# A change to a kernel

A Trainium2 kernel in Tile for eight cores. Each change is traced through the code before it is run; then its result is given, and at the end why.

## The inputs

From the reference program:

~~~python
kernel_name = 'mk_seq_preln_d1_jaxref_r8_9f2772'
_drawn_inputs = setup_float32
def setup_float32(seed: int=0):
    np.random.seed(seed)
    _w = jnp.asarray
    def _L0_attn_setup():
        import jax, jax.numpy as jnp
        import numpy as np
        NUM_HEADS = 1
        LN_EPS = 1e-05
        key = jax.random.key(0)
        ks = jax.random.split(key, 4)
        B, L, D = (8, 512, 128)
        x = jax.random.normal(ks[0], (B, L, D), dtype=jnp.float32)
        qkv_w = jax.random.normal(ks[1], (3 * D, D), dtype=jnp.float32) * np.float32(np.sqrt(1.0 / D))
        qkv_b = jnp.zeros((3 * D,), dtype=jnp.float32)
        proj_w = jax.random.normal(ks[2], (D, D), dtype=jnp.float32) * np.float32(np.sqrt(1.0 / D))
        proj_b = jnp.zeros((D,), dtype=jnp.float32)
        return {'x': x, 'norm_w': jnp.ones((D,), dtype=jnp.float32), 'norm_b': jnp.zeros((D,), dtype=jnp.float32), 'qkv_w': qkv_w, 'qkv_b': qkv_b, 'proj_w': proj_w, 'proj_b': proj_b}
    _L0_attn_in = _L0_attn_setup()
    def _L0_ffn_setup():
        import jax, jax.numpy as jnp
        import numpy as np
        E, D, F = (8, 128, 512)
        B, S = (4, 256)
        def _layernorm(x, g, b, eps=1e-05):
            mu = jnp.mean(x, axis=-1, keepdims=True)
            var = jnp.var(x, axis=-1, keepdims=True)
            return (x - mu) * jax.lax.rsqrt(var + eps) * g + b
        key = jax.random.key(0)
        ks = jax.random.split(key, 5)
        return {'input_features': jax.random.normal(ks[0], (B, S, D), jnp.float32), 'centroids': jax.random.normal(ks[1], (E, D), jnp.float32) * 0.1, 'ln_g': jnp.ones((E, D), jnp.float32), 'ln_b': jnp.zeros((E, D), jnp.float32), 'w1': jax.random.normal(ks[2], (E, F, D), jnp.float32) * (1.0 / np.sqrt(D).astype(np.float32)), 'b1': jnp.zeros((E, F), jnp.float32), 'w2': jax.random.normal(ks[3], (E, D, F), jnp.float32) * (1.0 / np.sqrt(F).astype(np.float32)), 'b2': jnp.zeros((E, D), jnp.float32)}
    _L0_ffn_in = _L0_ffn_setup()
    _d = {'L0_attn_x': _L0_attn_in['x'], 'L0_attn_norm_w': _L0_attn_in['norm_w'], 'L0_attn_norm_b': _L0_attn_in['norm_b'], 'L0_attn_qkv_w': _L0_attn_in['qkv_w'], 'L0_attn_qkv_b': _L0_attn_in['qkv_b'], 'L0_attn_proj_w': _L0_attn_in['proj_w'], 'L0_attn_proj_b': _L0_attn_in['proj_b'], 'L0_ffn_centroids': _L0_ffn_in['centroids'], 'L0_ffn_ln_g': _L0_ffn_in['ln_g'], 'L0_ffn_ln_b': _L0_ffn_in['ln_b'], 'L0_ffn_w1': _L0_ffn_in['w1'], 'L0_ffn_b1': _L0_ffn_in['b1'], 'L0_ffn_w2': _L0_ffn_in['w2'], 'L0_ffn_b2': _L0_ffn_in['b2']}
    _x0 = _d['L0_attn_x']
    _d['L0_attn_x'] = jax.random.normal(jax.random.fold_in(jax.random.key(0), 1), (16, 256, 128), dtype=_x0.dtype)
    del _x0
    return _d
def setup_float32(seed=0):
    import zlib
    import numpy as np
    out = dict(_drawn_inputs(seed))
    spreads = {'L0_attn_norm_w': (1.0, 0.2),
     'L0_attn_norm_b': (0.0, 0.1),
     'L0_attn_qkv_b': (0.0, 0.1),
     'L0_attn_proj_b': (0.0, 0.1),
     'L0_ffn_ln_g': (1.0, 0.2),
     'L0_ffn_ln_b': (0.0, 0.41),
     'L0_ffn_b1': (0.0, 0.422),
     'L0_ffn_b2': (0.0, 0.305)}
    factors = {}
    for name, (base, spread) in spreads.items():
        noise = np.random.default_rng([zlib.crc32(name.encode()), seed]).standard_normal(out[name].shape)
        drawn = base * np.exp(spread * noise) if base else spread * noise
        out[name] = jnp.asarray(drawn.astype(out[name].dtype))
    for name, factor in factors.items():
        out[name] = (out[name] * factor).astype(out[name].dtype)
    return out
def setup_inputs():
    return {k: jnp.asarray(v).astype(jnp.bfloat16) for k, v in setup_float32(0).items()}
~~~

## The kernel

This version passes the check below.

~~~python
import math
import concourse.bass as bass
from concourse import mybir
from concourse.libnrt import PhysicalAddress
from concourse.replica_groups import get_dma_mask_from_physical, logical_to_physical_core_id
FP32 = mybir.dt.float32
BF16 = mybir.dt.bfloat16
FP16 = mybir.dt.float16
I16 = mybir.dt.int16
I32 = mybir.dt.int32
ACTF = mybir.ActivationFunctionType
ALU = mybir.AluOpType
AX = mybir.AxisListType
EPS = 1e-5
CAP = 64
ALLAX = ("core_a", "core_b", "hbm")
def input_shard_spec():
    return {
        "L0_attn_x": (ALLAX, None, None),
        "L0_ffn_ln_g": (ALLAX, None),
        "L0_ffn_ln_b": (ALLAX, None),
        "L0_ffn_w1": (ALLAX, None, None),
        "L0_ffn_b1": (ALLAX, None),
        "L0_ffn_w2": (ALLAX, None, None),
    }
def bf16(v):
    m, e = math.frexp(v)
    return math.ldexp(round(m * 256), e - 8)
def kernel(tc, ins, outs):
    nc = tc.nc
    out = outs[0]
    groups = [list(range(8))]
    x = ins["L0_attn_x"]
    ET = mybir.EngineType
    with (
        tc.sbuf_pool(name="sb", bufs=1) as sb,
        tc.psum_pool(name="ps", bufs=7) as ps,
        tc.psum_pool(name="psd", bufs=1) as psd,
        tc.manual_schedule(engines={ET.PE, ET.Activation, ET.DVE, ET.Pool}),
    ):
        def T(shape, dt, name):
            return sb.tile(shape, dt, name=name)
        def PS(dt=FP32):
            n = 512 if dt == FP32 else 1024
            return ps.tile([128, n], dt, name="ps", tag="ps")
        mm = nc.tensor.matmul
        tr = nc.tensor.transpose
        V, A, G = nc.vector, nc.scalar, nc.gpsimd
        xb = T([128, 4, 128], BF16, "xb")
        nc.sync.dma_start(
            out=xb[:].rearrange("p (n j) d -> p n j d", j=2),
            in_=x[:, :, :].rearrange("n (p j) d -> p n j d", j=2),
        )
        warm = T([128, 1], FP32, "warm")
        V.memset(warm[:], 1.0)
        A.activation(out=warm[:], in_=warm[:], func=ACTF.Exp)
        wqkv = T([128, 3, 128], BF16, "wqkv")
        A.dma_start(out=wqkv[:], in_=ins["L0_attn_qkv_w"][:, :].rearrange("(c p) d -> p c d", p=128))
        def zeros(eng, t):
            eng.memset(t.bitcast(FP32), 0.0)
        def col(name, src, eng):
            t = T([128, 1], BF16, name)
            eng.dma_start(out=t[:], in_=src.rearrange("(p o) -> p o", o=1))
            return t
        def row0(name, src, n, eng):
            t = T([128, n], BF16, name)
            zeros(V, t[:])
            eng.dma_start(out=t[0:1, :], in_=src)
            return t
        nwc = col("nwc", ins["L0_attn_norm_w"][:], nc.sync)
        w1s = T([128, 4, 128], BF16, "w1s")
        A.dma_start(out=w1s[:], in_=ins["L0_ffn_w1"][0, :, :].rearrange("(p c) d -> p c d", c=4))
        nbc = col("nbc", ins["L0_attn_norm_b"][:], nc.sync)
        bqp = row0("bqp", ins["L0_attn_qkv_b"][:].rearrange("(o f) -> o f", o=1), 384, nc.sync)
        b1p = row0("b1p", ins["L0_ffn_b1"][:, :], 512, nc.sync)
        c8 = T([128, 128], BF16, "c8")
        zeros(V, c8[:])
        nc.sync.dma_start(out=c8[0:8, :], in_=ins["L0_ffn_centroids"][:, :])
        wp = T([128, 128], BF16, "wp")
        nc.sync.dma_start(out=wp[:], in_=ins["L0_attn_proj_w"][:, :])
        pbc = col("pbc", ins["L0_attn_proj_b"][:], nc.sync)
        w2s = T([128, 512], BF16, "w2s")
        nc.sync.dma_start(out=w2s[:], in_=ins["L0_ffn_w2"][0, :, :])
        b2q = T([128, 4, 128], BF16, "b2q")
        zeros(V, b2q[:])
        for i in range(4):
            nc.sync.dma_start(out=b2q[8 * i:8 * i + 8, i, :], in_=ins["L0_ffn_b2"][:, :])
        b2p = T([128, 1024], BF16, "b2p")
        ohT = T([128, 128], BF16, "ohT")
        ohs = T([128, 128], BF16, "ohs")
        ident = T([128, 128], BF16, "ident")
        zeros(G, ident[:])
        G.affine_select(out=ident[:], in_=ident[:], compare_op=ALU.not_equal, fill=1.0, base=0,
                        pattern=[[-1, 128]], channel_multiplier=1)
        idm = T([128, 128], FP16, "idm")
        zeros(G, idm[:])
        G.affine_select(out=idm[:], in_=idm[:], compare_op=ALU.not_equal, fill=1.0, base=-1,
                        pattern=[[-1, 128]], channel_multiplier=1)
        G.memset(idm[0:1, 0:127], -1.0)
        gc = col("gc", ins["L0_ffn_ln_g"][0, :], nc.gpsimd)
        lbc = col("lbc", ins["L0_ffn_ln_b"][0, :], nc.gpsimd)
        ones = T([128, 128], BF16, "ones")
        V.memset(ones[:], 1.0)
        e0 = T([128, 128], BF16, "e0")
        zeros(V, e0[:])
        V.memset(e0[0:1, :], 1.0)
        e127 = T([128, 128], BF16, "e127")
        zeros(V, e127[:])
        V.memset(e127[0:1, 127:128], 1.0)
        z = T([128, 4, 130], FP16, "z")
        V.memset(z[:, :, 128:129], 1.0)
        z2 = T([128, 4, 130], BF16, "z2")
        EPS2 = EPS * EPS / (1.0 + EPS)
        mcap = T([128, 1], FP32, "mcap")
        V.memset(mcap[:], -float(CAP))
        epc = T([128, 1], BF16, "epc")
        root = (128 * EPS2) ** 0.5
        hi = bf16(root)
        V.memset(epc[:], 0.0)
        V.memset(epc[0:1, :], hi)
        V.memset(epc[32:33, :], bf16(root - hi))
        ex = T([128, 4, 1], FP32, "ex")
        V.memset(ex[:], -0.5)
        exh = T([128, 4, 1], FP32, "exh")
        V.memset(exh[:], 0.5)
        bpt = T([128, 128], FP16, "bpt")
        zeros(V, bpt[:])
        icm = T([128, 137], FP16, "icm")
        V.memset(icm[:, 136:137], 1.0 / 128)
        id16 = T([128, 128], FP16, "id16")
        utri = T([128, 128], BF16, "utri")
        off = T([128, 32], BF16, "off")
        iop = T([128, 4], FP32, "iop")
        iot = T([128, 8 * CAP], I16, "iot")
        G.iota(iot[:], pattern=[[1, 8 * CAP]], base=0, channel_multiplier=0)
        scr = psd.tile([128, 512], FP32, name="scr", tag="scr")
        def keep_busy(k):
            for _ in range(k):
                mm(scr[:, 0:128], ident[:], ident[:], start=True, stop=True)
        def power(out, in0, eps, exponent, name, eng=G):
            t = T(list(in0.shape), FP32, name)
            eng.tensor_scalar(out=t[:], in0=in0, scalar1=eps, scalar2=None, op0=ALU.add)
            G.tensor_tensor(out=out, in0=t[:], in1=exponent, op=ALU.pow)
        keep_busy(20)
        st = T([128, 4, 6], FP32, "st")
        mv = T([128, 4, 2], FP32, "mv")
        s12 = T([128, 4, 1], FP32, "s12")
        r12 = T([128, 4, 1], FP32, "r12")
        r1 = T([128, 4, 1], FP32, "r1")
        nwf = T([128, 2], FP32, "nwf")
        ba = T([128, 128], FP16, "ba")
        be = T([128, 128], BF16, "be")
        rho = T([128, 4, 1], FP32, "rho")
        def half(n):
            return slice(2 * n, 2 * n + 2)
        def norm(i):
            V.tensor_scalar(out=z[:, i, 0:128], in0=xb[:, i, :], scalar1=mv[:, i, 0:1],
                            scalar2=r12[:, i, :], op0=ALU.subtract, op1=ALU.mult)
        def stats(i):
            V.bn_stats(out=st[:, i, :], in_=xb[:, i, :])
        def aggr(i):
            V.bn_aggr(out=mv[:, i, :], in_=st[:, i, :])
        def rstd(n):
            power(r12[:, half(n), :], mv[:, half(n), 1:2], EPS2, ex[:, half(n), :], f"vr{n}", V)
        stats(0)
        stats(1)
        aggr(0)
        aggr(1)
        V.tensor_copy(out=id16[:], in_=ident[:])
        rstd(0)
        stats(2)
        stats(3)
        V.tensor_copy(out=nwf[:, 0:1], in_=nwc[:])
        aggr(2)
        aggr(3)
        V.tensor_scalar(out=ba[:, 0:127], in0=idm[:, 0:127], scalar1=nwf[:, 0:1], scalar2=None, op0=ALU.mult)
        rstd(1)
        V.tensor_copy(out=ba[:, 127:128], in_=nbc[:])
        norm(0)
        norm(1)
        V.tensor_scalar(out=icm[:, 0:128], in0=id16[:], scalar1=-1.0 / 128, scalar2=None, op0=ALU.add)
        V.tensor_copy(out=nwf[:, 1:2], in_=gc[:])
        power(r1[:], mv[:, :, 1:2], EPS, ex[:], "v1", V)
        V.tensor_copy(out=be[:, 127:128], in_=lbc[:])
        V.tensor_scalar(out=be[:, 0:127], in0=idm[:, 0:127], scalar1=nwf[:, 1:2], scalar2=None, op0=ALU.mult)
        norm(2)
        norm(3)
        pt = PS(BF16)
        for c in range(3):
            tr(pt[:, c * 128:(c + 1) * 128], wqkv[:, c, :], ident[:])
        wT = T([128, 384], FP16, "wT")
        A.copy(out=wT[:], in_=pt[:, 0:384])
        keep_busy(3)
        pt1 = PS(BF16)
        for c in range(4):
            tr(pt1[:, c * 128:(c + 1) * 128], w1s[:, c, :], ident[:])
        w1T = T([128, 512], BF16, "w1T")
        pq = PS()
        mm(pq[:, 0:256], e127[:], bqp[:, 0:256], start=True, stop=False)
        mm(pq[:, 0:256], ba[:], wT[:, 0:256], start=False, stop=True)
        wqk = T([128, 256], FP16, "wqk")
        wv = T([128, 128], FP16, "wv")
        g = T([128, 2, 128], FP16, "g")
        t1 = T([128, 2, 128], FP16, "t1")
        nmx = T([128, 2], FP32, "nmx")
        pr = T([128, 2, 128], FP16, "pr")
        sm = T([128, 2], FP32, "sm")
        wsend = T([128, 2, 512], BF16, "wsend")
        dg = T([128, 4, 128], FP16, "dg")
        zT = T([128, 512], FP16, "zT")
        wpa = T([128, 138], FP16, "wpa")
        cb = T([128, 8], FP16, "cb")
        pg = [PS(), PS()]
        def gram(n):
            for j in range(2):
                zi = z[:, 2 * n + j, 1:129]
                mm(pg[n][:, 0:128], zi, zi, start=j == 0, stop=j == 1)
        def score(n):
            mm(pg[n][:, 256:384], wqk[:, 0:128], t1[:, n, :], start=True, stop=True)
        def neg_max(n):
            V.tensor_reduce(out=nmx[:, n:n + 1], in_=pg[n][:, 256:384], axis=AX.X, op=ALU.max, negate=True)
        def expo(n):
            A.activation(out=pr[:, n, :], in_=pg[n][:, 256:384], func=ACTF.Exp,
                         bias=nmx[:, n:n + 1], scale=1.0, accum_out=sm[:, n:n + 1])
        wall = [T([128, 8, 512], BF16, f"wall{k}") for k in range(2)]
        weights = tc.collective(replica_groups=groups, shared_outs=[w[:] for w in wall], sems=2)
        cw = weights.__enter__()
        incs = []
        def send_weights(k):
            incs.append(cw.remote_dma_broadcast_einops(wall[k][:], wsend[:, k, :], remote_sem=cw.sems[k],
                                                       repeat="R p f -> S p R f"))
        A.copy(out=wqk[:], in_=pq[:, 0:256])
        gram(0)
        A.activation(out=g[:, 0, :], in_=pg[0][:, 0:128], func=ACTF.Copy, scale=1.0 / 16)
        A.copy(out=w1T[:], in_=pt1[:, 0:512])
        pc = PS()
        mm(pc[:, 0:128], c8[:], ident[:], start=True, stop=True)
        ct = T([128, 8], FP16, "ct")
        pw1 = [PS(), PS()]
        for h in range(2):
            mm(pw1[h][:, 0:256], e127[:], b1p[:].rearrange("o (p c) -> o c p", c=4)[:, 2 * h:2 * h + 2, :],
               start=True, stop=False)
        mm(pg[0][:, 128:256], g[:, 0, :], wqk[:, 128:256], start=True, stop=True)
        gram(1)
        V.tensor_copy(out=ct[:], in_=pc[:, 0:8])
        A.copy(out=t1[:, 0, :], in_=pg[0][:, 128:256])
        V.reciprocal(out=s12[:], in_=r12[:])
        mm(pc[:, 128:136], icm[:, 0:128], ct[:], start=True, stop=True)
        V.tensor_scalar(out=g[:, 1, :], in0=pg[1][:, 0:128], scalar1=1.0 / 16, scalar2=None, op0=ALU.mult)
        score(0)
        for h in range(2):
            mm(pw1[h][:, 0:256], be[:], w1T[:, h * 256:(h + 1) * 256], start=False, stop=True)
        mm(pg[1][:, 128:256], g[:, 1, :], wqk[:, 128:256], start=True, stop=True)
        neg_max(0)
        V.tensor_copy(out=icm[:, 128:136], in_=pc[:, 128:136])
        A.copy(out=t1[:, 1, :], in_=pg[1][:, 128:256])
        V.tensor_copy(out=wsend[:, 0, 0:256], in_=pw1[0][:, 0:256])
        A.copy(out=wsend[:, 0, 256:512], in_=pw1[1][:, 0:256])
        send_weights(0)
        pp = PS()
        mm(pp[:, 0:137], wp[:], icm[:, 0:137], start=True, stop=True)
        mm(pp[:, 144:152], idm[:], icm[:, 128:136], start=True, stop=True)
        mm(pq[:, 256:384], bqp[:, 256:384], e127[:], start=True, stop=False)
        mm(pq[:, 256:384], wT[:, 256:384], ba[:], start=False, stop=True)
        score(1)
        V.scalar_tensor_tensor(out=rho[:], in0=r1[:], scalar=1.0, in1=s12[:], op0=ALU.add, op1=ALU.mult)
        expo(0)
        V.tensor_copy(out=wpa[:, 0:137], in_=pp[:, 0:137])
        neg_max(1)
        pz = PS(FP16)
        for i in range(4):
            tr(pz[:, i * 128:(i + 1) * 128], z[:, i, 1:129], id16[:])
        expo(1)
        V.tensor_copy(out=cb[:], in_=pp[:, 144:152])
        V.tensor_copy(out=bpt[:, 127:128], in_=pbc[:])
        A.copy(out=wv[:], in_=pq[:, 256:384])
        pt2 = PS(BF16)
        w2v = w2s[:].rearrange("d (p c) -> d c p", c=4)
        for c in range(4):
            tr(pt2[:, c * 128:(c + 1) * 128], w2v[:, c, :], ident[:])
        keep_busy(4)
        A.copy(out=zT[:], in_=pz[:, 0:512])
        wps = T([128, 2, 138], FP16, "wps")
        u = T([128, 2, 138], FP16, "u")
        m = T([128, 2, 138], FP16, "m")
        zc = T([128, 4, 8], FP32, "zc")
        pu = [PS(), PS()]
        def diag(i, eng):
            eng.tensor_scalar(out=dg[:, i, :], in0=id16[:], scalar1=rho[:, i, :], scalar2=None, op0=ALU.mult)
        for n in range(2):
            V.reciprocal(out=sm[:, n:n + 1], in_=sm[:, n:n + 1])
            V.tensor_scalar(out=wps[:, n, 0:137], in0=wpa[:, 0:137], scalar1=sm[:, n:n + 1], scalar2=None,
                            op0=ALU.mult)
            mm(pu[n][:, 0:137], pr[:, n, :], wps[:, n, 0:137], start=True, stop=True)
            keep_busy(2)
        po = [PS(), PS()]
        pov = [p[:].rearrange("p (j f) -> p j f", j=2) for p in po]
        def own(n):
            for j in range(2):
                mm(pov[n][:, j, 128:129], ones[:], epc[:], start=j == 0, stop=False)
            for j in range(2):
                mm(pov[n][:, j, 0:128], dg[:, 2 * n + j, :], z[:, 2 * n + j, 0:128], start=False, stop=False)
        diag(0, G)
        diag(1, G)
        V.tensor_copy(out=u[:, 0, 0:137], in_=pu[0][:, 0:137])
        for i in range(4):
            mm(pp[:, 160 + 8 * i:168 + 8 * i], zT[:, i * 128:(i + 1) * 128], cb[:], start=True, stop=True)
        A.copy(out=u[:, 1, 0:137], in_=pu[1][:, 0:137])
        A.copy(out=wsend[:, 1, 0:256], in_=pt2[:, 0:256])
        for n in range(2):
            mm(pu[n][:, 256:393], bpt[:], icm[:, 0:137], start=True, stop=False)
        for n in range(2):
            mm(pu[n][:, 256:393], wv[:], u[:, n, 0:137], start=False, stop=True)
            if n == 0:
                own(0)
        diag(2, V)
        diag(3, V)
        V.tensor_copy(out=m[:, 0, 0:137], in_=pu[0][:, 256:393])
        A.copy(out=m[:, 1, 0:137], in_=pu[1][:, 256:393])
        V.tensor_tensor(out=zc[:], in0=pp[:, 160:192].rearrange("p (i e) -> p i e", i=4),
                        in1=rho[:].to_broadcast([128, 4, 8]), op=ALU.mult)
        V.tensor_copy(out=wsend[:, 1, 256:512], in_=pt2[:, 256:512])
        G.affine_select(out=utri[:], in_=ones[:], compare_op=ALU.is_gt, fill=0.0, base=0,
                        pattern=[[1, 128]], channel_multiplier=-1)
        G.iota(off[:, 0:16].rearrange("p (j e) -> p j e", j=2), pattern=[[0, 2], [CAP, 8]], base=0,
               channel_multiplier=0, allow_small_or_imprecise_dtypes=True)
        G.iota(off[:, 16:32].rearrange("p (j k q) -> p j k q", j=2, q=2), pattern=[[0, 2], [2 * CAP, 4], [-CAP, 2]],
               base=CAP, channel_multiplier=0, allow_small_or_imprecise_dtypes=True)
        G.iota(iop[:], pattern=[[2 * CAP, 4]], base=0, channel_multiplier=1, allow_small_or_imprecise_dtypes=True)
        zeros(G, ohs[:])
        zeros(G, b2p[:])
        nc.sync.dma_start(out=b2p[127:128, :], in_=ins["L0_ffn_b2"][:, :].rearrange("(o e) d -> o (e d)", o=1))
        send_weights(1)
        for k in range(2):
            cw.wait_inc(cw.sems[k], incs[k], acquire=[wall[k][:]])
        weights.__exit__(None, None, None)
        own(1)
        pa = [PS(), PS()]
        pav = [p[:, 0:32].rearrange("p (j f) -> p j f", j=2) for p in pa]
        for n in range(2):
            for i in (2 * n, 2 * n + 1):
                mm(pav[n][:, i % 2, 0:9], zT[:, i * 128:(i + 1) * 128], m[:, n, 128:137], start=True, stop=True)
            for i in (2 * n, 2 * n + 1):
                mm(pov[n][:, i % 2, 0:128], zT[:, i * 128:(i + 1) * 128], m[:, n, 0:128], start=False, stop=i % 2 == 1)
        aff = T([128, 4, 8], FP32, "aff")
        mx = T([128, 4, 1], FP32, "mx")
        oh = T([128, 4, 8], BF16, "oh")
        sl = T([128, 4, 8], FP32, "sl")
        slot = T([128, 4, 1], FP32, "slot")
        slh = T([128, 4, 1], FP16, "slh")
        P = T([128, 4, 8 * CAP], BF16, "P")
        v2 = T([128, 4, 1], FP32, "v2")
        junk = T([128, 4, 130], BF16, "junk")
        m2 = T([128, 4, 1], FP32, "m2")
        sbc = T([128, 512], FP16, "sbc")
        cnt = T([128, 16], FP32, "cnt")
        for n in range(2):
            for i in (2 * n, 2 * n + 1):
                A.activation(out=junk[:, i, 0:129], in_=pov[n][:, i % 2, 0:129], func=ACTF.Square, scale=128 ** -0.5,
                             accum_out=v2[:, i, :])
            G.tensor_tensor(out=z2[:, half(n), 128:129], in0=v2[:, half(n), :], in1=exh[:, half(n), :], op=ALU.pow)
        for n in range(2):
            A.copy(out=z2[:, half(n), 0:128], in_=pov[n][:, :, 0:128])
        def r_aff(n):
            V.tensor_tensor(out=aff[:, half(n), :], in0=pav[n][:, :, 0:8], in1=zc[:, half(n), :], op=ALU.add)
        def r_max(n):
            V.tensor_reduce(out=mx[:, half(n), :], in_=aff[:, half(n), :], axis=AX.X, op=ALU.max)
        def r_hot(n):
            V.tensor_tensor(out=oh[:, half(n), :], in0=aff[:, half(n), :],
                            in1=mx[:, half(n), :].to_broadcast([128, 2, 8]), op=ALU.is_equal)
            mm(pa[n][:, 64:80], e0[:], off[:, 16 * n:16 * n + 16], start=True, stop=False)
            mm(pa[n][:, 64:80], utri[:], oh[:, half(n), :].rearrange("p i e -> p (i e)"), start=False, stop=False)
            mm(pa[n][:, 72:80], ones[:], oh[:, 2 * n, :], start=False, stop=True)
        def r_mean(n):
            V.tensor_tensor(out=m2[:, half(n), :], in0=pav[n][:, :, 8:9], in1=mv[:, half(n), 0:1], op=ALU.add)
        def r_slot(n):
            for i in (2 * n, 2 * n + 1):
                V.scalar_tensor_tensor(out=sl[:, i, :], in0=pa[n][:, 64 + 8 * (i % 2):72 + 8 * (i % 2)], scalar=1.0,
                                       in1=oh[:, i, :], op0=ALU.mult, op1=ALU.mult, accum_out=slot[:, i, :])
        def perm(i):
            V.tensor_scalar(out=P[:, i, :], in0=iot[:], scalar1=slot[:, i, :], scalar2=None, op0=ALU.is_equal)
        yf = T([128, 4, 128], FP32, "yf")
        A.copy(out=yf[:, half(0), :], in_=pov[0][:, :, 0:128])
        cm = T([128, 2], FP32, "cm")
        r_aff(0)
        r_max(0)
        keep_busy(6)
        r_hot(0)
        r_aff(1)
        r_max(1)
        r_slot(0)
        keep_busy(3)
        r_hot(1)
        perm(0)
        ohv = oh[:].rearrange("p (n j) e -> p n j e", j=2)
        pk = pa[0][:, 96:112].rearrange("p (n e) -> p n e", n=2)
        mm(pk, ones[:], ohv[:, :, 0, :], start=True, stop=False)
        mm(pk, ones[:], ohv[:, :, 1, :], start=False, stop=True)
        perm(1)
        r_slot(1)
        A.copy(out=slh[:], in_=slot[:])
        A.copy(out=yf[:, half(1), :], in_=pov[1][:, :, 0:128])
        perm(2)
        perm(3)
        V.tensor_tensor(out=ohs[:, 0:32].rearrange("p (i e) -> p i e", i=4), in0=oh[:],
                        in1=z2[:, :, 128:129].to_broadcast([128, 4, 8]), op=ALU.mult)
        r_mean(0)
        r_mean(1)
        keep_busy(6)
        r2 = T([128, 4, 1], FP32, "r2")
        al = T([128, 4, 1], FP32, "al")
        r2p = T([128, 4, 1], FP32, "r2p")
        vs = T([128, 4, 1], FP32, "vs")
        power(r2[:], v2[:], EPS - EPS2, ex[:], "vr2", V)
        G.tensor_tensor(out=al[:], in0=mx[:], in1=r2[:], op=ALU.mult)
        G.tensor_scalar(out=r2p[:], in0=r2[:], scalar1=1.0, scalar2=None, op0=ALU.add)
        zgs = T([128, 8, 128], BF16, "zgs")
        zgv = zgs[:].rearrange("p (k q) (h s) -> p k q h s", q=2, h=2)
        pgz = [PS(), PS(), PS()]
        pb = PS()
        gv = [p[:].rearrange("p (k q s) -> p k q s", k=4, q=2) for p in pgz]
        for i in range(2):
            mm(pgz[0][:], z2[:, i, 1:129], P[:, i, :], start=i == 0, stop=i == 1)
        for i in range(4):
            mm(pb[:, i * 128:(i + 1) * 128], slh[:, i, :].to_broadcast([128, 128]), id16[:], start=True, stop=True)
        for i in range(2, 4):
            for h in range(2):
                mm(pgz[1 + h][:, 0:256], z2[:, i, 1:129],
                   P[:, i, :].rearrange("p (k q s) -> p k q s", k=4, q=2)[:, :, 1 - h, :], start=i == 2, stop=i == 3)
            if i == 2:
                ptb = PS(BF16)
                tr(ptb[:, 0:128], ohs[:], ident[:])
        for q in range(2):
            A.copy(out=zgv[:, :, q, q, :], in_=gv[0][:, :, q, :])
        A.copy(out=ohT[:], in_=ptb[:, 0:128])
        V.tensor_copy(out=sbc[:], in_=pb[:])
        for k in (0, 2):
            V.tensor_copy(out=zgv[:, k:k + 2, 0, 1, :],
                          in_=pgz[1][:, k * 64:k * 64 + 128].rearrange("p (k s) -> p k s", k=2))
        A.copy(out=zgv[:, :, 1, 0, :], in_=pgz[2][:, 0:256].rearrange("p (k s) -> p k s", k=4))
        PT = T([128, 4, 512], BF16, "PT")
        def ptile(k):
            V.tensor_scalar(out=PT[:, k, :], in0=sbc[:], scalar1=iop[:, k:k + 1], scalar2=None, op0=ALU.is_equal)
        base = T([128, 4, 128], FP32, "base")
        flag = T([128, 1], I32, "flag")
        res = []
        for k in range(4):
            res.append(T([128, 4, 256], BF16, f"res{k}"))
            zeros(G, res[k][:, 1 - k % 2:4, :])
        hT = T([128, 8, 512], BF16, "hT")
        ys = T([128, 4, 2, 128], BF16, "ys")
        py = [None] * 8
        pf = [None] * 2
        ph1 = {}
        def up_part(e, n):
            if e not in ph1:
                ph1[e] = PS()
            h = (n + e) % 2
            for c in range(4):
                mm(ph1[e][:, c * 128 + h * CAP:c * 128 + (h + 1) * CAP], wall[0][:, e, c * 128:(c + 1) * 128],
                   zgs[:, e, h * CAP:(h + 1) * CAP], start=True, stop=True)
        def up(e):
            if e in ph1:
                ph = ph1[e]
                up_part(e, 1)
            else:
                ph = PS()
                for c in range(4):
                    mm(ph[:, c * 128:(c + 1) * 128], wall[0][:, e, c * 128:(c + 1) * 128], zgs[:, e, :],
                       start=True, stop=True)
            if e == 7:
                A.activation(out=hT[:, e, 0:256], in_=ph[:, 0:256], func=ACTF.Relu)
                V.tensor_scalar(out=hT[:, e, 256:512], in0=ph[:, 256:512], scalar1=0.0, scalar2=None, op0=ALU.max)
            elif e % 2 == 0:
                A.activation(out=hT[:, e, :], in_=ph[:], func=ACTF.Relu)
            else:
                V.tensor_scalar(out=hT[:, e, :], in0=ph[:], scalar1=0.0, scalar2=None, op0=ALU.max)
        def down(e):
            py[e] = PS()
            o = py[e][:, 0:128]
            for c in range(4):
                mm(o, hT[:, e, c * 128:(c + 1) * 128], wall[1][:, e, c * 128:(c + 1) * 128], start=c == 0, stop=c == 3)
        def yevac(k):
            lo, hi = slice(0, CAP), slice(CAP, 128)
            A.copy(out=ys[lo, k, 0, :], in_=py[2 * k][lo, 0:128])
            V.tensor_copy(out=ys[hi, k, 0, :], in_=py[2 * k + 1][hi, 0:128])
            A.copy(out=ys[hi, k, 1, :], in_=py[2 * k][hi, 0:128])
            V.tensor_copy(out=ys[lo, k, 1, :], in_=py[2 * k + 1][lo, 0:128])
        def scatter(k, n):
            for j in range(2):
                i = 2 * n + j
                mm(pf[n][:, j * 128:(j + 1) * 128], PT[:, k, i * 128:(i + 1) * 128], ys[:, k, n, :],
                   start=False, stop=(k == 3 and j == 1))
        for i in range(4):
            G.tensor_scalar(out=base[:, i, :], in0=yf[:, i, :], scalar1=r2p[:, i, :], scalar2=m2[:, i, :],
                            op0=ALU.mult, op1=ALU.add)
        lo, hi = slice(0, CAP), slice(CAP, 128)
        def gate():
            A.activation(out=al[:], in_=al[:], func=ACTF.Exp, scale=-1.0)
            G.tensor_scalar(out=al[:], in0=al[:], scalar1=1.0, scalar2=None, op0=ALU.add)
            G.tensor_tensor(out=vs[:], in0=al[:], in1=v2[:], op=ALU.mult)
            G.tensor_tensor(out=vs[:], in0=al[:], in1=vs[:], op=ALU.mult)
            G.tensor_tensor(out=al[:], in0=vs[:], in1=ex[:], op=ALU.pow)
        for e in (0, 2, 1):
            up_part(e, 0)
        up(0)
        up(1)
        up(2)
        pf[0], pf[1] = psd.tile([128, 512], FP32, name="pf0", tag="scr"), PS()
        for i in range(4):
            mm(pf[i // 2][:, i % 2 * 128:(i % 2 + 1) * 128], ohT[:], b2q[:, i, :], start=i % 2 == 0, stop=False)
        up(3)
        ptile(0)
        up(4)
        down(0)
        down(1)
        yevac(0)
        gate()
        A.activation(out=cnt[:], in_=pa[0][:, 96:112], func=ACTF.Identity, accum_out=cm[:, 1:2])
        A.activation(out=cnt[:], in_=pa[0][:, 96:112], func=ACTF.Relu, bias=mcap[:], accum_out=cm[:, 0:1])
        ptile(1)
        up(5)
        down(2)
        up(6)
        down(3)
        scatter(0, 0)
        yevac(1)
        V.scalar_tensor_tensor(out=flag[:], in0=cm[:, 1:2], scalar=-512.0, in1=cm[:, 0:1], op0=ALU.add, op1=ALU.add)
        ptile(2)
        ptile(3)
        up(7)
        down(4)
        scatter(0, 1)
        down(5)
        scatter(1, 0)
        yevac(2)
        many = nc.values_load(flag[0:1, 0:1], engines=(ET.PE, ET.Activation, ET.DVE))
        down(6)
        down(7)
        scatter(1, 1)
        scatter(2, 0)
        scatter(2, 1)
        A.copy(out=ys[lo, 3, 0, :], in_=py[6][lo, 0:128])
        A.copy(out=ys[hi, 3, 1, :], in_=py[6][hi, 0:128])
        V.tensor_copy(out=ys[hi, 3, 0, :], in_=py[7][hi, 0:128])
        scatter(3, 0)
        A.copy(out=ys[lo, 3, 1, :], in_=py[7][lo, 0:128])
        scatter(3, 1)
        z2T = T([128, 512], BF16, "z2T")
        hd = T([128, 4, 512], BF16, "hd")
        wgt = T([128, 8], FP32, "wgt")
        ohd = T([128, 4, 8], FP32, "ohd")
        with tc.If(many > 0):
            V.tensor_scalar(out=wgt[:], in0=off[:, 0:8], scalar1=-1.0, scalar2=8.0 * CAP, op0=ALU.mult, op1=ALU.add)
            for i in range(4):
                V.tensor_tensor(out=ohd[:, i, :], in0=oh[:, i, :], in1=wgt[:], op=ALU.mult)
            V.tensor_reduce(out=mx[:], in_=ohd[:], axis=AX.X, op=ALU.max)
            V.tensor_tensor(out=ohd[:], in0=ohd[:], in1=mx[:].to_broadcast([128, 4, 8]), op=ALU.is_equal)
            V.tensor_tensor(out=ohd[:], in0=ohd[:], in1=al[:].to_broadcast([128, 4, 8]), op=ALU.mult)
            V.memset(al[:], 0.0)
            pT = PS(BF16)
            for i in range(4):
                tr(pT[:, i * 128:(i + 1) * 128], z2[:, i, 1:129], ident[:])
            A.copy(out=z2T[:], in_=pT[:, 0:512])
            ph = [PS(), PS()]
            pd = PS()
            for e in range(8):
                for c in range(4):
                    mm(ph[c % 2][:], wall[0][:, e, c * 128:(c + 1) * 128], z2T[:], start=True, stop=True)
                    A.activation(out=hd[:, c, :], in_=ph[c % 2][:], func=ACTF.Relu)
                for i in range(4):
                    tok = slice(i * 128, (i + 1) * 128)
                    mm(pd[:, tok], z2T[:, tok], b2p[:, e * 128:(e + 1) * 128], start=True, stop=False)
                    for c in range(4):
                        mm(pd[:, tok], hd[:, c, tok], wall[1][:, e, c * 128:(c + 1) * 128], start=False, stop=c == 3)
                for i in range(4):
                    V.scalar_tensor_tensor(out=base[:, i, :], in0=pd[:, i * 128:(i + 1) * 128],
                                           scalar=ohd[:, i, e:e + 1], in1=base[:, i, :], op0=ALU.mult, op1=ALU.add)
        fin = [T([128, 2, 128], BF16, f"fin{n}") for n in range(2)]
        for i in range(4):
            V.scalar_tensor_tensor(out=fin[i // 2][:, i % 2, :], in0=pf[i // 2][:, i % 2 * 128:(i % 2 + 1) * 128],
                                   scalar=al[:, i, :], in1=base[:, i, :], op0=ALU.mult, op1=ALU.add)
        ov = out[:, :, :].rearrange("(r n) (p j) d -> p r n (j d)", r=8, j=2)
        src = [fin[n][:].rearrange("p i d -> p (i d)") for n in range(2)]
        with tc.collective(replica_groups=groups, shared_outs=[r[:] for r in res], sems=4) as cc2:
            send_to_rank0(tc, cc2, res, src)
        for n in range(2):
            nc.scalar.dma_start(out=ov[:, 0, n, :], in_=src[n])
            nc.sync.dma_start(out=ov[:, 1:4, n, :], in_=res[2 * n][:, 1:4, :])
            nc.sync.dma_start(out=ov[:, 4:8, n, :], in_=res[2 * n + 1][:])
def send_to_rank0(tc, cc, res, src):
    for arm in tc.SwitchCoreId([mybir.EngineType.Pool], n=128):
        rank = arm.logical % 8
        first = arm.logical - rank
        node = getattr(arm, "node_id_4", 0)
        p0 = logical_to_physical_core_id(first, node)
        if rank == 0:
            total = [0, 0]
            for r in range(1, 8):
                pr = logical_to_physical_core_id(first + r, node)
                total[r // 4] += bin(get_dma_mask_from_physical(pr, p0)).count("1")
            cc.wait_entry_barrier(synchronizes=[r[:] for r in res])
            for k in range(4):
                cc.wait_inc(cc.sems[k], total[k % 2], acquire=[res[k][:]])
        else:
            mask = get_dma_mask_from_physical(arm.pa.phys, p0)
            pa = PhysicalAddress.from_phys(p0)
            for n in range(2):
                k = 2 * n + rank // 4
                cc.remote_dma(res[k][:, rank % 4, :], src[n], remote_sem=cc.sems[k], pid=pa.pnc, routing_id=pa.rid,
                              dma_engine_mask=mask)
~~~

## The check

Each version is built for the chip and then run in the instruction-level simulator with its race detector on. The run must end, and the outputs must be finite and agree with the reference within bounds. A version can fail by a data race, a semaphore race, a deadlock, NaN or inf, wrong values, a read of memory that it has not written, or a refusal by the build. The simulator fills memory that was never written with NaN and refuses most reads of bytes that still belong to an earlier tile. Tile gives a tile its slot at its first write; tiles of one tag take their slots in the order in which the code first writes them, while other ready work may be reordered; a deadlock over slots is found when the kernel is built.

## Change 1, to the kernel above

~~~diff
--- before.py
+++ after.py
@@ -133,6 +133,10 @@
         iop = T([128, 4], FP32, "iop")
         iot = T([128, 8 * CAP], I16, "iot")
         G.iota(iot[:], pattern=[[1, 8 * CAP]], base=0, channel_multiplier=0)
+        res = [T([128, 4, 256], BF16, f"res{k}") for k in range(4)]
+        def clear(k):
+            zeros(G, res[k][:, 1 - k % 2:4, :])
+        clear(0)
         scr = psd.tile([128, 512], FP32, name="scr", tag="scr")
         def keep_busy(k):
             for _ in range(k):
@@ -256,6 +260,7 @@
         A.copy(out=t1[:, 1, :], in_=pg[1][:, 128:256])
         V.tensor_copy(out=wsend[:, 0, 0:256], in_=pw1[0][:, 0:256])
         A.copy(out=wsend[:, 0, 256:512], in_=pw1[1][:, 0:256])
+        clear(3)
         send_weights(0)
         pp = PS()
         mm(pp[:, 0:137], wp[:], icm[:, 0:137], start=True, stop=True)
@@ -293,6 +298,9 @@
                             op0=ALU.mult)
             mm(pu[n][:, 0:137], pr[:, n, :], wps[:, n, 0:137], start=True, stop=True)
             keep_busy(2)
+        pm = [PS(), PS()]
+        for n in range(2):
+            mm(pm[n][:, 0:137], bpt[:], icm[:, 0:137], start=True, stop=False)
         po = [PS(), PS()]
         pov = [p[:].rearrange("p (j f) -> p j f", j=2) for p in po]
         def own(n):
@@ -308,15 +316,12 @@
         A.copy(out=u[:, 1, 0:137], in_=pu[1][:, 0:137])
         A.copy(out=wsend[:, 1, 0:256], in_=pt2[:, 0:256])
         for n in range(2):
-            mm(pu[n][:, 256:393], bpt[:], icm[:, 0:137], start=True, stop=False)
-        for n in range(2):
-            mm(pu[n][:, 256:393], wv[:], u[:, n, 0:137], start=False, stop=True)
-            if n == 0:
-                own(0)
+            mm(pm[n][:, 0:137], wv[:], u[:, n, 0:137], start=False, stop=True)
+            own(n)
         diag(2, V)
         diag(3, V)
-        V.tensor_copy(out=m[:, 0, 0:137], in_=pu[0][:, 256:393])
-        A.copy(out=m[:, 1, 0:137], in_=pu[1][:, 256:393])
+        V.tensor_copy(out=m[:, 0, 0:137], in_=pm[0][:, 0:137])
+        A.copy(out=m[:, 1, 0:137], in_=pm[1][:, 0:137])
         V.tensor_tensor(out=zc[:], in0=pp[:, 160:192].rearrange("p (i e) -> p i e", i=4),
                         in1=rho[:].to_broadcast([128, 4, 8]), op=ALU.mult)
         V.tensor_copy(out=wsend[:, 1, 256:512], in_=pt2[:, 256:512])
@@ -329,12 +334,13 @@
         G.iota(iop[:], pattern=[[2 * CAP, 4]], base=0, channel_multiplier=1, allow_small_or_imprecise_dtypes=True)
         zeros(G, ohs[:])
         zeros(G, b2p[:])
+        clear(1)
+        clear(2)
         nc.sync.dma_start(out=b2p[127:128, :], in_=ins["L0_ffn_b2"][:, :].rearrange("(o e) d -> o (e d)", o=1))
         send_weights(1)
         for k in range(2):
             cw.wait_inc(cw.sems[k], incs[k], acquire=[wall[k][:]])
         weights.__exit__(None, None, None)
-        own(1)
         pa = [PS(), PS()]
         pav = [p[:, 0:32].rearrange("p (j f) -> p j f", j=2) for p in pa]
         for n in range(2):
@@ -443,10 +449,6 @@
             V.tensor_scalar(out=PT[:, k, :], in0=sbc[:], scalar1=iop[:, k:k + 1], scalar2=None, op0=ALU.is_equal)
         base = T([128, 4, 128], FP32, "base")
         flag = T([128, 1], I32, "flag")
-        res = []
-        for k in range(4):
-            res.append(T([128, 4, 256], BF16, f"res{k}"))
-            zeros(G, res[k][:, 1 - k % 2:4, :])
         hT = T([128, 8, 512], BF16, "hT")
         ys = T([128, 4, 2, 128], BF16, "ys")
         py = [None] * 8
@@ -491,9 +493,6 @@
                 i = 2 * n + j
                 mm(pf[n][:, j * 128:(j + 1) * 128], PT[:, k, i * 128:(i + 1) * 128], ys[:, k, n, :],
                    start=False, stop=(k == 3 and j == 1))
-        for i in range(4):
-            G.tensor_scalar(out=base[:, i, :], in0=yf[:, i, :], scalar1=r2p[:, i, :], scalar2=m2[:, i, :],
-                            op0=ALU.mult, op1=ALU.add)
         lo, hi = slice(0, CAP), slice(CAP, 128)
         def gate():
             A.activation(out=al[:], in_=al[:], func=ACTF.Exp, scale=-1.0)
@@ -504,6 +503,10 @@
         for e in (0, 2, 1):
             up_part(e, 0)
         up(0)
+        gate()
+        for i in range(4):
+            G.tensor_scalar(out=base[:, i, :], in0=yf[:, i, :], scalar1=r2p[:, i, :], scalar2=m2[:, i, :],
+                            op0=ALU.mult, op1=ALU.add)
         up(1)
         up(2)
         pf[0], pf[1] = psd.tile([128, 512], FP32, name="pf0", tag="scr"), PS()
@@ -515,7 +518,6 @@
         down(0)
         down(1)
         yevac(0)
-        gate()
         A.activation(out=cnt[:], in_=pa[0][:, 96:112], func=ACTF.Identity, accum_out=cm[:, 1:2])
         A.activation(out=cnt[:], in_=pa[0][:, 96:112], func=ACTF.Relu, bias=mcap[:], accum_out=cm[:, 0:1])
         ptile(1)
@@ -527,13 +529,13 @@
         yevac(1)
         V.scalar_tensor_tensor(out=flag[:], in0=cm[:, 1:2], scalar=-512.0, in1=cm[:, 0:1], op0=ALU.add, op1=ALU.add)
         ptile(2)
-        ptile(3)
         up(7)
         down(4)
         scatter(0, 1)
         down(5)
         scatter(1, 0)
         yevac(2)
+        ptile(3)
         many = nc.values_load(flag[0:1, 0:1], engines=(ET.PE, ET.Activation, ET.DVE))
         down(6)
         down(7)
~~~

### Trace

**Step 1. The hunks in order.**
- H1: `res` (four tiles, [128, 4, 256] BF16) is declared early. `clear(k)` wraps the memset on Pool, and `clear(0)` runs after the `iot` iota.
- H2: `clear(3)` on Pool, before `send_weights(0)`.
- H3: new PSUM tiles `pm[0]`, `pm[1]`, tag "ps" (7 slots). The `bpt` x `icm` matmuls go there, ahead of `po`.
- H4: the `pu[n][:, 256:393]` matmuls become `pm[n][:, 0:137]`. `own(n)` now runs for both n inside the loop, and the `m` copies read `pm`.
- H5: `clear(1)` and `clear(2)` on Pool before `send_weights(1)`. The `own(1)` after the weights collective is removed.
- H6: the old `res` block is removed.
- H7: the four `base` ops on Pool move from before `gate`'s definition to after `up(0)` and `gate()`.
- H8: `gate()` moves from after `yevac(0)` to after `up(0)`.
- H9: `ptile(3)` moves from before `up(7)` to after `yevac(2)`.

**Step 2. The clears.** Is every byte of `res` still zeroed before it is read? `zeros(G, res[k][:, 1 - k % 2:4, :])` covers rows 1..3 for k = 0, 2 and rows 0..3 for k = 1, 3. The output reads `res[2 * n][:, 1:4, :]` and `res[2 * n + 1][:]`, which are the same rows. All four calls exist: 0, 3, 1, 2. The names `zeros`, `T` and `G` are bound before the definition. Rows 1..3 are 3 x 256 x 2 = 1536 bytes, a whole number of FP32 words. The remote writes into `res` belong to `cc2`, which opens after all four. On Pool, `clear(3)` follows `diag`-free code and has no input to wait for, so it adds only time before `send_weights(0)`. SBUF size is unchanged, since the same tiles are merely declared elsewhere.

**Step 3. PSUM slots, new order.** Do two more "ps" tiles cause a cycle? The first-write order is `pt`, `pt1`, `pq`, `pg0`, `pc`, `pw1[0]`, `pw1[1]`, `pg1`, `pp`, `pz`, `pt2`, `pu0`, `pu1`, `pm0`, `pm1`, `po0`, `po1`, `pa0`, `pa1`.

At `pm0` the following have had their last reader earlier in the code:
- `pq` by `A.copy(out=wv[:]...)`
- `pg0` and `pg1` by `expo(0)` and `expo(1)`
- `pz` by `A.copy(out=zT[:]...)`
- `pc` by the `icm` copy
- `pw1` by the `wsend` copies

Still live are `pp`, `pt2`, `pu0`, `pu1`. With `pm0` and `pm1` that makes six.

`po0` is first written in `own(0)` after `mm(pm[0]..., u[:, 0, ...])`, and takes the seventh slot or that of `pu0`. `po1` is first written in `own(1)`. By then `V.tensor_copy(out=u[:, 0, 0:137], in_=pu[0][:, 0:137])` and `A.copy(out=u[:, 1, 0:137], in_=pu[1][:, 0:137])` both stand above it and are the last readers of `pu`. At most six tiles are then live. For `pa0` and `pa1`, the `m` copies, `zc` and the second `wsend` copy stand above. No release lies below its taker, so there is no cycle.

**Step 4. Accumulation in `pm`.** Each `pm[n]` has a bank of its own. `start=True` on the `bpt` product clears its bits, and the `wv` product with `start=False, stop=True` adds over the same columns 0:137. The Trainium skill says a first_mm clears the whole 2 KiB bank on the quadrants written; nothing else is open in that bank. `bpt[:, 127:128]` is written by the copy from `pbc` above, the rest by `zeros(V, bpt[:])`, and `icm[:, 0:137]` is complete. Formerly `pu` held both products in one bank; now there is less to interfere.

**Step 5. `own(1)` at its new place.** Who writes what it reads? The body is:

`mm(pov[n][:, j, 128:129], ones[:], epc[:], start=j == 0, stop=False)`
`mm(pov[n][:, j, 0:128], dg[:, 2 * n + j, :], z[:, 2 * n + j, 0:128], start=False, stop=False)`

For n = 0 the stationary operands are `dg[:, 0, :]` and `dg[:, 1, :]`. `diag(0, G)` and `diag(1, G)` write them above. That is sound.

For n = 1 they are `dg[:, 2, :]` and `dg[:, 3, :]`. The writers are `diag(2, V)` and `diag(3, V)`. In the new text those two lines stand directly below the loop that calls `own(n)`:

`mm(pm[n][:, 0:137], wv[:], u[:, n, 0:137], start=False, stop=True)`
`own(n)`
`diag(2, V)`
`diag(3, V)`

Before the change `own(1)` came after `weights.__exit__`, well below both. Could another line have filled those two slices? `dg = T([128, 4, 128], FP16, "dg")` has no memset, and the only writer in the kernel is `diag`. The slices are 256 bytes per partition each, and neither was touched before.

Could the dependency tracking turn the order round? Tracking follows the order in which the code issues instructions. The matmul comes first, so the pair becomes a write after a read: `diag(2, V)` is made to wait for `own(1)`, not the reverse. PE and DVE are also under `manual_schedule`. The read therefore happens before the write on every schedule.

**Step 6. What that read gives.** `dg` got its slot at `diag(0, G)`, and the bytes of slices 2 and 3 inside it were never written, so the simulator's fill of NaN is there. The matmul would put NaN into `po[1]` columns 0:128 and 128 + 0:128, from there to `z2`, `v2`, `yf` and the second half of the tokens. The cause is a read of unwritten memory; the NaN is its consequence. It does not hang: `own(1)` waits only for its slot and for work that stands above it, and the `diag` lines merely follow.

**Step 7. `gate` and `base`.** `gate()` reads `al` (from `G.tensor_tensor(out=al[:], in0=mx[:], in1=r2[:]...)`), `v2` and `ex`, all above `up(0)`. It writes `al` and `vs`, and the fallback and `fin` read `al` below. The `base` ops read `yf`, `r2p`, `m2`, all written above, and first `base` use is below. Pool waits for one ScalarE Exp, whose input Pool wrote earlier, so no circle arises.

**Step 8. `ptile(3)`.** It writes `PT[:, 3, :]`, and the first reader is `scatter(3, 0)` after `down(7)`. The write stands above it, and `sbc` and `iop` are ready.

**Step 9. Weighing.** The clears, the slots, `pm`, `gate`, `base` and `ptile(3)` all hold. One fault remains and is certain on any schedule: `own(1)` loads `dg[:, 2, :]` and `dg[:, 3, :]` before `diag(2, V)` and `diag(3, V)` write them. It is met at those matmuls, ahead of any output. The forecast is a read of never-written memory, with NaN as the possible alternative label for the same event.

Verdict before the run: it reads memory that it has not written, or goes out of bounds (chance of passing: 3 in 100).

### Result

The version read memory that it had not written, or went out of bounds.

~~~text
concourse.bass_interp.WorkerFailure: Worker process crashed during simulation: 2 (exit code 1), 5 (exit code 1), 7 (exit code 1)
Worker 2 raised RuntimeError: Attempt to read data for sbuf tensor dg_278 (id: 68) accessed memory that's uninitialized
(The other workers' errors are in this exception's `raised`, and on stderr.)
~~~

## Trying a fix

Step 5 of the trace found this fault. The message's `dg_278` (id: 68), named by worker 2, is the tile `dg`; workers 5 and 7 also exited with code 1, their errors unprinted. `diag(2, V)` and `diag(3, V)` must precede the loop that calls `own(1)`.

~~~diff
--- before.py
+++ after.py
@@ -316,9 +316,9 @@
         A.copy(out=u[:, 1, 0:137], in_=pu[1][:, 0:137])
         A.copy(out=wsend[:, 1, 0:256], in_=pt2[:, 0:256])
+        diag(2, V)
+        diag(3, V)
         for n in range(2):
             mm(pm[n][:, 0:137], wv[:], u[:, n, 0:137], start=False, stop=True)
             own(n)
-        diag(2, V)
-        diag(3, V)
         V.tensor_copy(out=m[:, 0, 0:137], in_=pm[0][:, 0:137])
         A.copy(out=m[:, 1, 0:137], in_=pm[1][:, 0:137])
~~~

All four slices of `dg` are now written before the loop, so `own(1)` waits for `diag(3, V)`. The two moved lines need only `rho` and `id16`, both ready above, and on the Vector queue they follow the copy of `pu[0]`, so no circle forms. No tile or slot is added, and `po[1]` can still take a slot freed by `pu`. A later fault hidden by the first stays possible in the moved clears or `gate`, but their operands are written earlier. Chance of passing: 93 in 100.

The patched version passed the check.

The run confirms that moving `diag(2, V)` and `diag(3, V)` above the loop removes the refused read, with no other fault met; the patched version was not run on a chip. The patch cures the fault and keeps every part of the change. It adds no wait beyond the one that `own(1)` needs for its operands. Calling `own(1)` below the `diag` lines would also mend it, at the cost of its place in the loop. No hunk was tested alone.

## Why change 1 failed

Deciding rule: issue order sets the dependency. With the read issued first, the later write waits for the read, and no schedule can fill the slices in time.

A chip would be harmed too (not run): the code gives `own(1)` leftover SBUF bytes as weights, so `po[1]`, the second half of the tokens, would rest on whatever those bytes hold.

The trace in hindsight. The forecast was right, and step 5 decided it.

Step 6 has one false number. It says NaN would reach "`po[1]` columns 0:128 and 128 + 0:128". `rearrange("p (j f) -> p j f", j=2)` on 512 columns gives f = 256, so the second block is columns 256 to 383. Its account of what NaN would reach is also too short. NaN in `v2` passes through `z2[:, :, 128:129]` into columns 16 to 31 of `ohs` and so into rows 16 to 31 of `ohT`. The products `mm(pf[i // 2]..., ohT[:], b2q[:, i, :]...)` sum over those rows for every i, and NaN times the zeros of `b2q` is NaN, so the first half of the tokens would be NaN as well.

The result settles whether the event counts as NaN or as an unwritten read: the simulator stopped at the read. The message does not print the slice. The patched version keeps the moves of `res`, `pm`, `gate`, `base` and `ptile(3)`, and its pass agrees with steps 2 to 4, 7 and 8 on those places.

To carry over. When a reader block is moved earlier, or a writer later, look up the writer of each slice that is read, index by index, and confirm that every writer whose values the reader needs still stands above it; a tile that is written in part does not cover its other slices.
